# A change to a kernel

A Trainium2 kernel in raw Bass. Each change is traced through the code before it is run; then its result is given, and at the end why.

## The inputs

The reference program's inputs, by name, type and shape:

~~~text
L0_attn_x: float32 [8, 512, 128]
L0_attn_Wq: float32 [128, 128]
L0_attn_bq: float32 [128]
L0_attn_Wk: float32 [128, 128]
L0_attn_bk: float32 [128]
L0_attn_Wv: float32 [128, 128]
L0_attn_bv: float32 [128]
L0_attn_Wo: float32 [128, 128]
L0_attn_bo: float32 [128]
L0_ffn_Wqkv: float32 [6, 128, 3072]
L0_ffn_q_scale: float32 [6, 64]
L0_ffn_k_scale: float32 [6, 64]
L0_ffn_Wo: float32 [6, 1024, 128]
L0_ffn_ln_g: float32 [6, 128]
L0_ffn_ln_b: float32 [6, 128]
L0_ffn_W1: float32 [6, 128, 682]
L0_ffn_b1: float32 [6, 682]
L0_ffn_W2: float32 [6, 341, 128]
L0_ffn_b2: float32 [6, 128]
L1_attn_Wq: float32 [128, 128]
L1_attn_bq: float32 [128]
L1_attn_Wk: float32 [128, 128]
L1_attn_bk: float32 [128]
L1_attn_Wv: float32 [128, 128]
L1_attn_bv: float32 [128]
L1_attn_Wp: float32 [128, 128]
L1_attn_bp: float32 [128]
L1_ffn_W_r: float32 [128, 128]
L1_ffn_W_k: float32 [128, 128]
L1_ffn_W_v: float32 [128, 128]
L1_ffn_mu_r: float32 [128]
L1_ffn_mu_k: float32 [128]
~~~

## The kernel

This version passes the check below. Parts that the changes do not touch are left out, as marked.

~~~python
import math
from contextlib import ExitStack, contextmanager
import numpy as np
import concourse.bass as bass
from concourse import mybir
F32 = mybir.dt.float32
BF16 = mybir.dt.bfloat16
I32 = mybir.dt.int32
ALU = mybir.AluOpType
ACT = mybir.ActivationFunctionType
AX = mybir.AxisListType
D = 128
NB = 8
T = 512
NT = T // 128
LN_EPS = 1e-5
H = 16
HD = D // H
# ... lines 19 to 23 left out
DH = 64
# ... lines 25 to 27 left out
NC = 4
CH = H // NC
# ... lines 30 to 32 left out
MASKED = -1e37
# ... lines 34 to 42 left out
    def next(self, sem, n=1):
        count = self.used.get(sem.name, (sem, 0))[1] + n
        self.used[sem.name] = (sem, count)
        return count
# ... lines 47 to 74 left out
        last = nc.vector.scalar_tensor_tensor(out=y, in0=t, scalar=1.5, in1=y, op0=ALU.add, op1=ALU.mult)
# ... lines 76 to 78 left out
def layernorm_pass(nc, name, C, sem, src, xc, sq, dst_parts, arrived=None, added=None, loads=None, fills=None):
    with ExitStack() as ctx:
        def sb(n, shape, dt=F32):
            return ctx.enter_context(nc.sbuf_tensor(f"{name}_{n}", shape, dt))
# ... lines 83 to 109 left out
                nc.tensor.matmul(mean_ps[b % 2][:], C["inv"][:], src[:, b, :], start=True, stop=True).then_inc(mean_ready, 1)
# ... lines 111 to 135 left out
        def _(v):
            tally = Tally()
            def add(b):
# ... lines 139 to 149 left out
            nc.vector.tensor_scalar(var[:], var_ps[:], LN_EPS, None, ALU.add).then_inc(step, 1)
# ... lines 151 to 157 left out
def attention_pass(nc, name, C, x, w, rope, x_in=None, added=None):
    wq_d, bqkv_d, wk_d, wv_d, bv_d, wo_d, bo_d = w
    with ExitStack() as ctx:
        def sb(n, shape, dt=F32):
            return ctx.enter_context(nc.sbuf_tensor(f"{name}_{n}", shape, dt))
        sem = ctx.enter_context(semaphore_set(nc, name))
# ... lines 164 to 173 stand in the diff
        parts = sb("parts", [D, SPLIT, 2, T], BF16)
        left = sb("left", [D, 2, T])
        qs = [sb(f"qs{i}", [ROWS, H, T], BF16) for i in range(2)]
        ks = [sb(f"ks{i}", [ROWS, H, T], BF16) for i in range(2)]
        vt = [sb(f"vt{i}", [D, NT, H, VW]) for i in range(2)]
# ... lines 179 to 189 left out
        loaded_pe, loaded_act, loaded_dve = sem("wpe"), sem("wact"), sem("wdve")
        loaded_pool = sem("wpool")
        filled = sem("filled")
        arrived = None if x_in is None else [sem(f"x{i}") for i in range(4)]
        def loads(sp):
            if x_in is not None:
                for i in range(4):
                    sp.dma_start(x[:, 2 * i:2 * i + 2, :], x_in[:, 2 * i:2 * i + 2, :]).then_inc(arrived[i], 16)
            for dst, src in ((wq, wq_d), (wk, wk_d), (wv, wv_d), (wo, wo_d)):
# ... lines 199 to 205 stand in the diff
            sp.dma_start(bv[:], bv_d.partition_broadcast(D)).then_inc(loaded_dve, 16)
        def fills(pool):
            done = Tally()
            for i in range(2):
                nc.gpsimd.memset(ks[i][64:ROWS], 1.0).then_inc(filled, 1)
                pool.wait_ge(filled, done.next(filled))
                nc.gpsimd.memset(vt[i][:], 0.0).then_inc(filled, 1)
                pool.wait_ge(filled, done.next(filled))
                nc.gpsimd.memset(vt[i][:, :, :, HD:HD + 1], 1.0).then_inc(filled, 1)
                pool.wait_ge(filled, done.next(filled))
        layernorm_pass(nc, f"{name}_ln", C, sem, x, lambda b: xn[:, b, :], qk, lambda b: [(slice(0, D), xn[:, b, :])],
                       arrived=None if x_in is None else [arrived[b // 2] for b in range(NB)], added=added, loads=loads, fills=fills)
        pair = [ctx.enter_context(nc.psum_tensor(f"{name}_pair{i}", [D, 2, T], F32)) for i in range(2)]
        st = [ctx.enter_context(nc.psum_tensor(f"{name}_st{i}", [D, T], F32)) for i in range(3)]
        op = ctx.enter_context(nc.psum_tensor(f"{name}_o", [D, T], F32))
        xs_ready = sem("xs")
# ... lines 222 to 226 left out
        turned = sem("turned")
# ... lines 228 to 235 left out
        s_ready = sem("sready")
# ... lines 237 to 248 left out
        wo_ready = sem("wor")
        rows_used = sem("rowsused")
# ... lines 251 to 257 stand in the diff
            unit(1, 2, 1, 0, None)
            with eng.Fori(0, NB // 2 - 2) as i:
# ... lines 260 to 266 left out
        def _(sp):
            def unit(par, s, m, e, f):
                seen = Tally()
                def load_heads(half, p):
                    h = slice(8 * half, 8 * half + 8)
                    for i in range(SPLIT):
                        r = i * SPLIT * HD
                        sp.dma_start(ks[p][r:r + SPLIT * HD, h, :],
                                     scratch[p][1].rearrange("j (e h) t -> (j e) h t", e=HD)[:, h, :]).then_inc(qs_full[half], 16)
                        for j in range(SPLIT):
                            r = (i * SPLIT + j) * HD
                            sp.dma_start(qs[p][r:r + HD, h, :],
                                         scratch[p][0, i].rearrange("(e h) t -> e h t", e=HD)[:, h, :]).then_inc(qs_full[half], 16)
# ... lines 280 to 341 left out
        def _(act):
            act.wait_ge(loaded_act, 16)
            def unit(par, s, m, e, f):
# ... lines 345 to 360 left out
                for n in range(H):
# ... lines 362 to 368 left out
                    if n == (2 if rope is None else 1) and m is not None:
                        nc.scalar.activation(xs[:], xn[:, m, :], ACT.Copy).then_inc(xs_ready, 1)
                    if n == 3 and f is not None:
                        act.wait_ge(of_ps, seen.next(of_ps))
                        nc.scalar.activation(of[:], pair[0][:, 0, :], ACT.Copy).then_inc(of_ready, 1)
                    if n == QK_STEP and s is not None:
                        act.wait_ge(proj_ready, seen.next(proj_ready))
                        nc.scalar.activation(qk[:, 0, :], pair[0][:, 0, :], ACT.Identity, bias=bqk[:, 0:1])
                        nc.scalar.activation(qk[:, 1, :], pair[0][:, 1, :], ACT.Identity, bias=bqk[:, 1:2]).then_inc(qk_ready, 1)
# ... lines 378 to 386 left out
                seen.next(pv_done, before + (H - 2 if e is not None else 0))
                seen.settle(act)
# ... lines 389 to 395 stand in the diff
                    v.wait_ge(otr_ready, seen.next(otr_ready))
                    o = pair[1][:, 0, :].rearrange("p (t r c) -> p t r c", t=NT, r=4)
                    nc.vector.reciprocal(rsum[:], o[:, :, :, HD]).then_inc(dve_step, 1)
                    v.wait_ge(dve_step, seen.next(dve_step))
                    nc.vector.tensor_tensor(ot[:, :, 4 * HD * g:4 * HD * (g + 1)].rearrange("p t (r e) -> p t r e", r=4),
                                            o[:, :, :, 0:HD], rsum[:].unsqueeze(3).to_broadcast([D, NT, 4, HD]),
                                            ALU.mult).then_inc(pair_dve[1], 1)
# ... lines 403 to 412 left out
                def maxima(n, i):
# ... lines 414 to 420 stand in the diff
                    if m is not None:
# ... lines 422 to 424 left out
                    if m is not None and n == 3:
                        v.wait_ge(v_ready, seen.next(v_ready))
                        nc.vector.tensor_tensor(vt[par][:, :, :, 0:HD], pair[1][:, 0, :].rearrange("p (k h e) -> p k h e", k=NT, e=HD),
                                                bv[:].rearrange("p (h e) -> p h e", e=HD).unsqueeze(1).to_broadcast([D, NT, H, HD]),
                                                ALU.add).then_inc(pair_dve[1], 1)
                    if f is not None and n == 4:
                        v.wait_ge(wo_ready, seen.next(wo_ready))
                        nc.vector.scalar_tensor_tensor(out=x[:, f, :], in0=pair[1][:, 0, :], scalar=bo[:, 0:1], in1=x[:, f, :],
# ... lines 433 to 442 stand in the diff
                        maxima(n, 1)
                    if s is not None and n == split_slots[0]:
                        ready = qk_ready if rope is None else rotated
                        v.wait_ge(ready, seen.next(ready))
                    if s is not None:
                        for k, slot in enumerate(split_slots):
                            if slot == n:
                                split(k)
                seen.settle(v)
# ... lines 452 to 458 stand in the diff
                before = 0 if f is None else 4
                def read(i):
                    if due[i] is not None:
                        pe.wait_ge(due[i], seen.next(due[i]))
                    due[i] = None
                def claim(i, released_by):
                    read(i)
                    due[i] = released_by
# ... lines 467 to 480 left out
                def maxima(n, i):
# ... lines 482 to 486 left out
                    last.then_inc(s_ready, 1)
# ... lines 488 to 491 left out
                        last = nc.tensor.transpose(pair[1][:, 0, 128 * t:128 * t + 128], oe[:, 128 * t:128 * t + 128], C["ident"][:])
# ... lines 493 to 501 left out
                for n in range(H):
# ... lines 503 to 529 left out
                    if n == 4 and f is not None:
                        if m is None:
                            read(0)
                        claim(1, pair_dve[1])
# ... lines 534 to 546 stand in the diff
                        pv(n - 1, 1 - par, before + 4 * n)
                    if n == 1 and e is not None:
# ... lines 549 to 554 left out
                            last = nc.tensor.transpose(pair[0][:, 0, 128 * t:128 * t + 128], ot[:, t, :], C["ident"][:])
                        last.then_inc(of_ps, 1)
                    if n == QK_STEP and s is not None:
                        claim(0, pair_act)
                        nc.tensor.matmul(pair[0][:, 0, :], wq[:], xn[:, s, :], start=True, stop=True)
                        nc.tensor.matmul(pair[0][:, 1, :], wk[:], xn[:, s, :], start=True, stop=True).then_inc(proj_ready, 1)
# ... lines 561 to 574 left out
def local_stack(nc, C, xs, x, x_kept, A):
    with ExitStack() as ctx:
        def sb(n, shape, dt=F32):
            return ctx.enter_context(nc.sbuf_tensor(f"l_{n}", shape, dt))
# ... lines 579 to 581 left out
        wo, w1, w2 = sb("wo", [D, INNER // D, D]), sb("w1", [D, 2 * DI]), sb("w2", [D, 3, D])
        vec = sb("vec", [D, NVEC])
# ... lines 584 to 591 stand in the diff
        sq = [sb(f"sq{a}", [D, 2, T]) for a in range(2)]
        sqs = [sb(f"sqs{a}", [D, T]) for a in range(2)]
        qn, kn = sb("qn", [D, 2, T]), sb("kn", [D, 2, T])
        kbd = [sb(f"kbd{i}", [D, 2, KC]) for i in range(2)]
        norm = sb("norm", [D, NT * 2 * CH + NT])
# ... lines 597 to 600 left out
        NSS = NT * 2 * CH
# ... lines 602 to 608 left out
        va_all = sb("va", [D, NC, NT, CH * DH])
        va = [va_all[:, c] for c in range(NC)]
        ot = sb("ot", [D, INNER // D, T])
        xcn, fsq = sb("xcn", [D, T]), sb("fsq", [D, T])
        xng, xnf = fsq, xc
# ... lines 614 to 620 stand in the diff
        wqkv_full, qkvec_full, pbd_full = ([sem(f"{n}{i}") for i in range(2)] for n in ("wqkv_full", "qkvec_full", "pbd_full"))
        def load_early(sp, p, l):
            sp.dma_start(wqkv[p][:], A["wqkv"][l]).then_inc(wqkv_full[p], 16)
            sp.dma_start(qkvec[p][:], A["vec"][l][:, 0:4]).then_inc(qkvec_full[p], 16)
        def load_late(sp, l):
            sp.dma_start(wo[:], A["wo"][l]).then_inc(S["late_pe"], 16)
            sp.dma_start(w1[:], A["w1"][l]).then_inc(S["late_pe"], 16)
            sp.dma_start(w2[:], A["w2"][l]).then_inc(S["late_pe"], 16)
            sp.dma_start(vec[:], A["vec"][l]).then_inc(S["late_dve"], 16)
            sp.dma_start(vec_act[:], A["vec"][l]).then_inc(S["late_act"], 16)
        def loads(sp):
            sp.dma_start(x_kept, x[:]).then_inc(S["kept"], 16)
            sp.dma_start(p[:].rearrange("p a b -> p (a b)"), A["mask"]).then_inc(S["mask_full"], 16)
            sp.dma_start(block4[:], A["block4"]).then_inc(S["consts_pe"], 16)
            sp.dma_start(tab[:], A["tab"]).then_inc(S["consts_dve"], 16)
# ... lines 636 to 638 left out
        def fills(pool):
            done = Tally()
            nc.gpsimd.memset(xs[64:128, :, 0:1], 0.0).then_inc(S["filled"], 1)
# ... lines 642 to 648 stand in the diff
                pool.wait_ge(S["filled"], done.next(S["filled"]))
            for i in range(2):
                nc.gpsimd.memset(pbd[i][:], 0.0).then_inc(S["filled"], 1)
                pool.wait_ge(S["filled"], done.next(S["filled"]))
            pool.wait_ge(S["mask_full"], 16)
            nc.gpsimd.tensor_copy(mask[:], p[:].rearrange("p a b -> p (a b)").rearrange("p (a b) -> p a b", a=2)).then_inc(S["filled"], 1)
            pool.wait_ge(S["filled"], done.next(S["filled"]))
# ... lines 656 to 658 left out
        layernorm_pass(nc, "b_ln", C, sem, x, lambda b: centred_tokens[:, T * b:T * b + T], sq[0], skewed, loads=loads, fills=fills)
        R = [ctx.enter_context(nc.psum_tensor(f"l_r{i}", [D, 2, T], F32)) for i in range(4)]
# ... lines 661 to 676 left out
        def live(c, lag, b, prev):
            return b is not None if c >= lag else prev is not None
        @block.sync
        def _(sp):
            def body(par, l, start, b, prev):
# ... lines 682 to 687 left out
                for c in range(NC):
                    if live(c, 3, b, prev):
                        sp.wait_ge(S["pbd_free"], seen.next(S["pbd_free"]))
                        sp.wait_ge(S["pt_ready"], seen.next(S["pt_ready"]))
                        band, turned = pbd[c % 2], pt[c % 2]
# ... lines 693 to 713 left out
        def _(pool):
            def body(par, l, start, b, prev):
# ... lines 716 to 730 left out
                for c in range(NC):
# ... lines 732 to 738 left out
                    if b is not None:
                        pool.wait_ge(S["sq_ready"], seen.next(S["sq_ready"]))
                        nc.gpsimd.tensor_tensor(sqs[0][:], sq[0][:, 0, :], sq[0][:, 1, :], ALU.add)
                        nc.gpsimd.tensor_tensor(sqs[1][:], sq[1][:, 0, :], sq[1][:, 1, :], ALU.add).then_inc(S["sq_sum"], 1)
                        nc.gpsimd.engine_nop().then_inc(S["sq_free"], 1)
                        for a in range(2):
                            pool.wait_ge(S["rq_ready"], seen.next(S["rq_ready"]))
                            nc.gpsimd.tensor_tensor(u[buf][:, 2 * a, :], t[a][:, 0, :], t[a][:, 3, :], ALU.subtract)
                            nc.gpsimd.tensor_tensor(u[buf][:, 2 * a + 1, :], t[a][:, 2, :], t[a][:, 1, :], ALU.add).then_inc(S["ra_ready"], 1)
                    if c == NC - 1:
                        seen.settle(pool)
                    if live(c, 2, b, prev):
                        pool.wait_ge(S["rec_ready"], seen.next(S["rec_ready"]))
                        nc.gpsimd.tensor_tensor(p[:], p[:], srec[:].unsqueeze(2).to_broadcast([D, NT * CH, 2 * WIN]),
                                                ALU.mult).then_inc(S["pn_ready"], 1)
                seen.settle(pool)
            layers(pool, body)
# ... lines 756 to 761 stand in the diff
                if start and prev is not None:
                    act.sem_inc(S["late_act"], -16)
                if b is not None:
                    nc.scalar.activation(xc[:], xs[:, b, 0:T], ACT.Copy).then_inc(S["xc_ready"], 1)
                def seeds(lo, hi, wanted, ready):
# ... lines 767 to 781 stand in the diff
                        act.drain().then_inc(S["sq_ready"], 1)
                    if has_var:
                        act.wait_ge(S["centred"], seen.next(S["centred"]))
                        nc.scalar.activation(fsq[:], xcn[:], ACT.Square).then_inc(S["fsq_ready"], 1)
                    if has_ss and c == 3:
# ... lines 787 to 792 stand in the diff
                        act.drain().then_inc(S["r2_act"], 1)
                    def expand():
                        act.wait_ge(S["rn_ready"], seen.next(S["rn_ready"]))
                        nc.scalar.activation(rnx[:], rn[:, 0:NSS].unsqueeze(2).to_broadcast([D, NSS, HALF]), ACT.Copy)\
                            .then_inc(S["rnx_ready"], 1)
                    def place_upper_band():
                        act.wait_ge(S["pt_ready_act"], seen.next(S["pt_ready_act"]))
# ... lines 800 to 815 left out
                    if has_var:
                        act.wait_ge(S["xng_ready"], seen.next(S["xng_ready"]))
# ... lines 818 to 823 stand in the diff
                        cc = (c - 3) % NC
                        nc.scalar.activation(ot[:, 2 * cc:2 * cc + 2, :], R[1][:], ACT.Copy).then_inc(S["ot_ready"], 1)
                    if c == 3 and prev is not None:
# ... lines 827 to 839 stand in the diff
                seen = Tally()
# ... lines 841 to 849 left out
                def rotate(a):
# ... lines 851 to 860 left out
                    nc.vector.engine_nop().then_inc(S["r0_dve"] if a == 0 else S["r1_dve"], 1)
                def transpose_p(c):
                    if live(c, 3, b, prev):
                        v.wait_ge(S["pt_free"], seen.next(S["pt_free"]))
                        v.wait_ge(S["pn_ready"], seen.next(S["pn_ready"]))
                        nc.vector.transpose(pt[c % 2][:].rearrange("p a u i -> p u a i"),
                                            p[:].rearrange("p u (a j) -> p u a j", a=2)).then_inc(S["pt_ready"], 1)
                        nc.vector.engine_nop().then_inc(S["pt_ready_act"], 1)
                for c in range(NC):
# ... lines 870 to 873 left out
                    def read_norm():
                        v.wait_ge(S["ss_ready"], seen.next(S["ss_ready"]))
                        nc.vector.tensor_scalar(norm[:, 0:NSS], R[3][:, 0, 0:NSS], 1e-24, None, ALU.max).then_inc(S["norm_ready"], 1)
                        nc.vector.engine_nop().then_inc(S["norm_read"], 1)
# ... lines 878 to 880 left out
                    if c == 3 and prev is not None:
                        v.wait_ge(S["wo_ready"], seen.next(S["wo_ready"]))
                        nc.vector.tensor_tensor(xs[0:64, prev, 0:T], xs[0:64, prev, 0:T], R[2][0:64, 0, :], ALU.add).then_inc(S["step"], 1)
                        nc.vector.tensor_tensor(xs[64:128, prev, 1:T + 1], xs[64:128, prev, 1:T + 1], R[2][64:128, 0, :],
                                                ALU.add).then_inc(S["x_ready"], 1)
                        v.wait_ge(S["step"], seen.next(S["step"]))
                        v.wait_ge(S["mean_ready"], seen.next(S["mean_ready"]))
                        nc.vector.tensor_tensor(xcn[:], xs[:, prev, 0:T], R[2][:, 1, :], ALU.subtract).then_inc(S["centred"], 1)
                    if c == 3 and has_ss:
                        read_norm()
                    if has_var:
                        v.wait_ge(S["var_ready"], seen.next(S["var_ready"]))
                        nc.vector.tensor_scalar(norm[:, NSS:], R[3][:, 1, 0:NT], LN_EPS, None, ALU.add).then_inc(S["normv_ready"], 1)
                        nc.vector.engine_nop().then_inc(S["normv_read"], 1)
# ... lines 895 to 897 left out
                    if has_var:
                        v.wait_ge(S["bc_ready"], seen.next(S["bc_ready"]))
                        nc.vector.scalar_tensor_tensor(out=xng[:], in0=xcn[:], scalar=vec[:, 4:5], in1=R[2][:, 0, :],
                                                       op0=ALU.mult, op1=ALU.mult).then_inc(S["xng_ready"], 1)
                    if live(c, 2, b, prev):
                        v.wait_ge(S["s_ready"], seen.next(S["s_ready"]))
                        sc = R[3][:].rearrange("p a b -> p (a b)").rearrange("p (u k) -> p u k", k=2 * WIN)
                        nc.vector.tensor_reduce(out=smax[:], in_=sc, op=ALU.max, axis=AX.X).then_inc(S["step"], 1)
# ... lines 906 to 912 stand in the diff
                                                R[0][:, 1 - a, :].unsqueeze(1).to_broadcast([D, 2, T]), ALU.mult).then_inc(S[ready], 1)
                        nc.vector.engine_nop().then_inc(S["r0_dve_b"], 1)
# ... lines 915 to 920 left out
                    if live(c, 2, b, prev):
                        v.wait_ge(S["p_ready"], seen.next(S["p_ready"]))
                        nc.vector.tensor_reduce(out=ssum[:], in_=p[:], op=ALU.add, axis=AX.X).then_inc(S["step"], 1)
                        v.wait_ge(S["step"], seen.next(S["step"]))
                        nc.vector.reciprocal(srec[:], ssum[:]).then_inc(S["rec_ready"], 1)
                    if has_ss and c < 3:
                        scale_by_norm(0)
                    if c == 3:
                        if prev is not None:
# ... lines 930 to 936 stand in the diff
                            v.wait_ge(S["f_ready"], seen.next(S["f_ready"]))
                            nc.vector.scalar_tensor_tensor(out=xs[0:64, prev, 0:T], in0=R[2][0:64, 0, :], scalar=vec[0:64, 8:9],
                                                           in1=xs[0:64, prev, 0:T], op0=ALU.add, op1=ALU.add)
                            nc.vector.scalar_tensor_tensor(out=xs[64:128, prev, 1:T + 1], in0=R[2][64:128, 0, :], scalar=vec[64:128, 8:9],
                                                           in1=xs[64:128, prev, 1:T + 1], op0=ALU.add, op1=ALU.add).then_inc(S["ffn_done"], 1)
# ... lines 942 to 948 left out
        def _(pe):
# ... lines 950 to 956 stand in the diff
                    if prev is not None:
# ... lines 958 to 960 left out
                def read(i):
                    for n in due[i]:
                        pe.wait_ge(S[n], seen.next(S[n]))
                    due[i] = []
                def claim(i, *released_by):
                    read(i)
                    due[i] = list(released_by)
                def output_products(first, last):
                    for j in range(first, last):
                        product = nc.tensor.matmul(R[2][:, 0, :], wo[:, j, :], ot[:, j, :], start=(j == 0), stop=(j == INNER // D - 1),
                                                   skip_group_check=True)
                    return product
                for c in range(NC):
                    pv_before = live(c - 1, 3, b, prev) if c else prev is not None
                    has_ss, has_var = live(c, 1, b, prev), c == 3 and prev is not None
                    def sums_of_squares():
                        claim(3)
                        pe.wait_ge(S["sq_sum"], seen.next(S["sq_sum"]))
                        for k in range(NT):
# ... lines 980 to 988 stand in the diff
                        for half in range(2):
                            o = 2 * D * c + D * half
                            for n in due[0][:1]:
                                pe.wait_ge(S[n], seen.next(S[n]))
                            due[0] = due[0][1:]
# ... lines 994 to 996 left out
                    elif pv_before:
                        pe.drain().then_inc(S["pbd_free"], 1)
                        pe.drain().then_inc(S["pt_free"], 1)
# ... lines 1000 to 1008 left out
                    if c == 3 and prev is not None:
                        pe.wait_ge(S["x_ready"], seen.next(S["x_ready"]))
                        nc.tensor.matmul(R[2][:, 1, :], C["inv"][:], xs[:, prev, 0:T], start=True, stop=True).then_inc(S["mean_ready"], 1)
                    if c == 3 and has_ss:
                        sums_of_squares()
                    if has_var:
                        if not has_ss:
                            claim(3)
# ... lines 1017 to 1023 stand in the diff
                        if c == 0:
                            pe.wait_ge(S["xc_ready"], seen.next(S["xc_ready"]))
                        claim(2, "r2_act")
                        for k in range(NT):
                            o = 2 * INNER + CH * DH * c
                            last = nc.tensor.matmul(R[2][:, k // 2, 256 * (k % 2):256 * (k % 2) + 256], xc[:, 128 * k:128 * k + 128],
                                                    wqkv[par][:, o:o + CH * DH], start=True, stop=True)
                            if k < 2 and pv_before:
# ... lines 1032 to 1042 stand in the diff
                                    for pair in range(2):
                                        W, heads = 4 * g + w, slice(64 * pair, 64 * pair + 64)
                                        last = nc.tensor.matmul(R[3][32 * w:32 * w + 32, pair, 128 * g:128 * g + 128],
# ... lines 1046 to 1048 left out
                        last.then_inc(S["s_ready"], 1)
# ... lines 1050 to 1072 left out
                    if live(c, 3, b, prev):
# ... lines 1074 to 1077 left out
                        for bank in range(CH // 2):
                            for g in range(NT):
                                span = NT + 1 if g < NT - 1 else NT
                                for side in range(2):
                                    h, q = 2 * bank + side, 64 * side
                                    o = ((bank * NT + g) * 2 + side) * WIN
                                    last = nc.tensor.matmul(R[1][q:q + 64, bank, 128 * g:128 * g + WIN * span], va[cc][:, g, DH * h:DH * h + DH],
                                                            pbd[c % 2][:, 0:span, o:o + WIN], start=(g == 0), stop=(g == NT - 1),
                                                            skip_group_check=True)
                        last.then_inc(S["pv_ready"], 1)
                    if c == 3 and prev is not None:
# ... lines 1089 to 1096 stand in the diff
                                                 stop=True).then_inc(S["a_ready" if half else "g_ready"], 1)
                            o += n
                        seen.settle(pe)
                        for i, n in enumerate(FCH):
                            pe.wait_ge(S["h_ready"], seen.next(S["h_ready"]))
                            last = nc.tensor.matmul(R[2][:, 0, :], w2[0:n, i, :], hid[i][0:n, :], start=(i == 0), stop=(i == 2))
# ... lines 1103 to 1109 stand in the diff
                    for i in range(4):
                        read(i)
                seen.settle(pe)
            layers(pe, body, hinted=True)
def gated_mix_pass(nc, C, x, wr_d, wk_d, wv_d, mu_d, out):
    with ExitStack() as ctx:
        def sb(n, shape, dt=F32):
            return ctx.enter_context(nc.sbuf_tensor(f"d_{n}", shape, dt))
        sem = ctx.enter_context(semaphore_set(nc, "d"))
        xn = sb("xn", [D, NB, T + 1])
# ... lines 1120 to 1122 left out
        prev = [[sb(f"prev{p}{a}", [D, T]) for a in range(2)] for p in range(2)]
# ... lines 1124 to 1127 left out
        w_pe, w_pool, filled = sem("wpe"), sem("wpool"), sem("filled")
        prev_ready, mix_ready, r_ready, k_ready = sem("prev"), sem("mix"), sem("r"), sem("k")
# ... lines 1130 to 1135 left out
        def fills(pool):
            done = Tally()
            nc.gpsimd.memset(xn[:, :, 0:1], 0.0).then_inc(filled, 1)
# ... lines 1139 to 1213 left out
def make_constants(nc, C):
    with ExitStack() as ctx:
# ... lines 1216 to 1218 left out
        def _(pool):
            nc.gpsimd.memset(C["ident"][:], 0.0).then_inc(step, 1)
# ... lines 1221 to 1224 left out
def model(nc, A, out):
    with ExitStack() as ctx:
        C = {"ident": ctx.enter_context(nc.sbuf_tensor("ident", [D, D], F32)),
             "inv": ctx.enter_context(nc.sbuf_tensor("inv", [D, D], F32))}
# ... lines 1229 to 1232 left out
        xs = ctx.enter_context(nc.sbuf_tensor("xs", [D, NB, T + 1], F32))
        x = ctx.enter_context(nc.sbuf_tensor("x", [D, NB, T], F32))
        def stack_result(b):
            return [(slice(0, 64), xs[0:64, b, 0:T]), (slice(64, 128), xs[64:128, b, 1:T + 1])]
# ... lines 1237 to 1243 stand in the diff
    freqs = np.arange(n, dtype=np.float32)[:, None] * inv[None, :].astype(np.float32)
    return np.cos(freqs).astype(np.float32), np.sin(freqs).astype(np.float32)
def layouts(inputs):
    g = {k: np.asarray(v) for k, v in inputs.items()}
    col = lambda *v: np.ascontiguousarray(np.stack(v, axis=-1))
    a = {"x": np.ascontiguousarray(g["L0_attn_x"].reshape(NB * T, D).T)}
    by_place = np.arange(D).reshape(H, HD).T.reshape(-1)
    for n, p in ((0, "L0_attn_"), (1, "L1_attn_")):
        a[f"L{n}_wq"], a[f"L{n}_wk"], a[f"L{n}_wv"] = g[p + "Wq"][:, by_place], g[p + "Wk"][:, by_place], g[p + "Wv"]
        a[f"L{n}_bqk"] = col(g[p + "bq"], g[p + "bk"])[by_place]
        a[f"L{n}_bv"] = g[p + "bv"]
        a[f"L{n}_wo"] = g[p + ("Wo" if n == 0 else "Wp")]
# ... lines 1256 to 1266 stand in the diff
    a["wo"] = g["L0_ffn_Wo"].reshape(DEPTH, INNER // D, D, D).transpose(0, 2, 1, 3)
    a["w1"] = g["L0_ffn_W1"]
    w2 = np.zeros((DEPTH, 3 * D, D), np.float32)
    w2[:, :DI] = g["L0_ffn_W2"]
    a["w2"] = w2.reshape(DEPTH, 3, D, D).transpose(0, 2, 1, 3)
# ... lines 1272 to 1282 left out
    cos, sin = rope_tables(T, DH)
# ... lines 1284 to 1287 left out
    inv = (np.float32(1.0) / scale).astype(np.float32)
# ... lines 1289 to 1293 left out
    a["mask"] = np.concatenate([np.tile(m, (1, 2)) for m in tiles], axis=1).astype(np.float32) * np.float32(MASKED)
# ... lines 1295 to 1309 left out
~~~

## The check

Each version is built for the chip and then run in the instruction-level simulator with its race detector on. The run must end, and the outputs must be finite and agree with the reference within bounds. A version can fail by a data race, a semaphore race, a deadlock, NaN or inf, wrong values, a read of memory that it has not written, or a refusal by the build. The simulator fills memory that was never written with NaN and refuses most reads of bytes that still belong to an earlier tile.

## Change 1, to the kernel above

~~~diff
--- before.py
+++ after.py
@@ -164,10 +164,12 @@
         xn = sb("xn", [D, NB, T])
         wq, wk, wv, wo = sb("wq", [D, D]), sb("wk", [D, D]), sb("wv", [D, D]), sb("wo", [D, D])
         bqk = sb("bqk", [D, 2])
+        if rope is not None:
+            wq_pair, wk_pair, bqk_pair = sb("wqp", [D, D]), sb("wkp", [D, D]), sb("bqkp", [D, 2])
         bo = sb("bo", [D, 1])
         bv = sb("bv", [D, D])
         if rope is not None:
-            cos, sin, turn = sb("cos", [D, T]), sb("sin", [D, T]), sb("turn", [D, D])
+            cos, sin = sb("cos", [D, T]), sb("sin", [D, T])
             rs = sb("rs", [D, 2, T])
         xs = sb("xs", [D, T])
         qk = sb("qk", [D, 2, T])
@@ -199,7 +201,9 @@
                 sp.dma_start(dst[:], src).then_inc(loaded_pe, 16)
             sp.dma_start(bqk[:], bqkv_d).then_inc(loaded_act, 16)
             if rope is not None:
-                sp.dma_start(turn[:], rope[2]).then_inc(loaded_pe, 16)
+                sp.dma_start(wq_pair[:], rope[2]).then_inc(loaded_pe, 16)
+                sp.dma_start(wk_pair[:], rope[3]).then_inc(loaded_pe, 16)
+                sp.dma_start(bqk_pair[:], rope[4]).then_inc(loaded_dve, 16)
                 sp.dma_start(sin[:], rope[1]).then_inc(loaded_dve, 16)
                 sp.dma_start(cos[:], rope[0]).then_inc(loaded_pool, 16)
             sp.dma_start(bo[:], bo_d).then_inc(loaded_dve, 16)
@@ -251,7 +255,8 @@
         rparts_free = sem("rpfree")
         block = ctx.enter_context(nc.Block())
         SC = HD ** -0.5
-        QK_STEP, ROWS_STEP = (4, 9) if rope is None else (5, 8)
+        QK_STEP, ROWS_STEP = (4, 9) if rope is None else (4, 8)
+        PAIR_STEP = 2
         def program(eng, unit):
             unit(1, 0, None, None, None)
             unit(0, 1, 0, None, None)
@@ -389,7 +394,7 @@
             program(act, unit)
         @block.vector
         def _(v):
-            v.wait_ge(loaded_dve, 32 if rope is None else 48)
+            v.wait_ge(loaded_dve, 32 if rope is None else 64)
             def unit(par, s, m, e, f):
                 seen = Tally()
                 def normalise(g):
@@ -414,7 +419,7 @@
                     v.wait_ge(s_ready, seen.next(s_ready))
                     nc.vector.tensor_reduce(out=nmax[:, n, 2 * i:2 * i + 2], in_=pair[i][:], op=ALU.max,
                                             axis=AX.X, negate=True).then_inc(pair_dve[i], 1)
-                split_slots = (4, 5, 6, 7, 8) if rope is None else (8, 8, 9, 9, 9)
+                split_slots = (4, 5, 6, 7, 8) if rope is None else (6, 7, 7, 8, 9)
                 for n in range(H):
                     if n == H - 2:
                         seen.settle(v)
@@ -433,10 +438,11 @@
                                                        op0=ALU.add, op1=ALU.add).then_inc(pair_dve[1], 1)
                     if e is not None and n in (5, 9, 13):
                         normalise(n // 4 - 1)
-                    if s is not None and rope is not None and n == 6:
+                    if s is not None and rope is not None and n == PAIR_STEP:
                         v.wait_ge(turned, seen.next(turned))
                         for a in range(2):
-                            last = nc.vector.tensor_tensor(rs[:, a, :], pair[1][:, a, :], sin[:], ALU.mult)
+                            last = nc.vector.scalar_tensor_tensor(out=rs[:, a, :], in0=pair[1][:, a, :], scalar=bqk_pair[:, a:a + 1],
+                                                                  in1=sin[:], op0=ALU.add, op1=ALU.mult)
                         last.then_inc(sin_ready, 1)
                         v.drain().then_inc(pair_dve[1], 1)
                     if m is not None:
@@ -452,7 +458,7 @@
             program(v, unit)
         @block.tensor
         def _(pe):
-            pe.wait_ge(loaded_pe, 64 if rope is None else 80)
+            pe.wait_ge(loaded_pe, 64 if rope is None else 96)
             due = {0: None, 1: None}
             def unit(par, s, m, e, f):
                 seen = Tally()
@@ -534,13 +540,10 @@
                         nc.tensor.matmul(pair[1][:, 0, :], wo[:], of[:], start=True, stop=True).then_inc(wo_ready, 1)
                     if n in (5, 9, 13) and e is not None:
                         transposed_output()
-                    if n == 6 and rope is not None and s is not None:
-                        if m is None:
-                            read(0)
+                    if n == PAIR_STEP and rope is not None and s is not None:
                         claim(1, pair_dve[1])
-                        for a in range(2):
-                            last = nc.tensor.matmul(pair[1][:, a, :], turn[:], qk[:, a, :], start=True, stop=True)
-                        last.then_inc(turned, 1)
+                        nc.tensor.matmul(pair[1][:, 0, :], wq_pair[:], xn[:, s, :], start=True, stop=True)
+                        nc.tensor.matmul(pair[1][:, 1, :], wk_pair[:], xn[:, s, :], start=True, stop=True).then_inc(turned, 1)
                     if n == 0 and f is not None:
                         pv(H - 1, par, 4)
                     if n > 0 and e is not None:
@@ -584,8 +587,8 @@
         vec_act = sb("vec_act", [D, NVEC])
         tab = sb("tab", [D, 4, T])
         mask = sb("mask", [D, 2, T], BF16)
-        ident16 = sb("ident16", [D, D], BF16)
         block4 = sb("block4", [D, CH])
+        zeros = sb("zeros", [D, 2, NT * 2 * CH])
         xc = sb("xc", [D, T])
         t = [x[:, 4 * a:4 * a + 4, :] for a in range(2)]
         u = [sb(f"u{i}", [D, 4, T]) for i in range(2)]
@@ -614,7 +617,7 @@
         hid = [fsq, xcn, sb("hid2", [D, T])]
         names = ("late_pe late_act late_dve late_free wqkv_free qkvec_free consts_pe consts_dve xc_ready q_dve q_act k_dve k_act v_act sq_free "
                  "r2_act r0_dve r1_dve r3_dve rq_ready ra_ready sq_sum sq_ready ss_ready norm_read norm_ready seed_ready rn_ready var_ready normv_read normv_ready seedv_ready rnv_ready rnx_ready b_ready r0_dve_b "
-                 "qn_ready kn_ready kbd_full s_ready t_ready p_ready rec_ready pn_ready pt_ready pt_ready_act pt_free pbd_free "
+                 "mask_placed r3_touched r3_cleared qn_ready kn_ready kbd_full s_ready t_ready p_ready rec_ready pn_ready pt_ready pt_ready_act pt_free pbd_free "
                  "va_ready pv_ready ot_ready wo_ready x_ready mean_ready centred fsq_ready bc_ready xng_ready "
                  "xnf_ready g_ready a_ready gelu_ready h_ready f_ready ffn_done step pstep kept fetched mask_full filled").split()
         S = {n: sem(n) for n in names}
@@ -642,7 +645,7 @@
             pool.wait_ge(S["filled"], done.next(S["filled"]))
             nc.gpsimd.memset(seed_bias[:], BITS_BIAS).then_inc(S["filled"], 1)
             pool.wait_ge(S["filled"], done.next(S["filled"]))
-            nc.gpsimd.tensor_copy(ident16[:], C["ident"][:]).then_inc(S["filled"], 1)
+            nc.gpsimd.memset(zeros[:], 0.0).then_inc(S["filled"], 1)
             pool.wait_ge(S["filled"], done.next(S["filled"]))
             for i in range(2):
                 nc.gpsimd.memset(kbd[i][:], 0.0).then_inc(S["filled"], 1)
@@ -756,6 +759,8 @@
         @block.scalar
         def _(act):
             act.sem_inc(S["sq_free"], 1)
+            act.wait_ge(S["r3_touched"], 2)
+            nc.scalar.activation(R[3][:, :, 0:NSS], zeros[:], ACT.Copy).then_inc(S["r3_cleared"], 1)
             nc.scalar.preload_act_table_set("exp_and_others")
             def body(par, l, start, b, prev):
                 seen = Tally()
@@ -767,15 +772,22 @@
                     act.wait_ge(wanted, seen.next(wanted))
                     nc.scalar.activation(seed[:, lo:hi], norm[:, lo:hi].bitcast(I32), ACT.Exp, bias=seed_bias[:],
                                          scale=BITS_TO_LOG).then_inc(ready, 1)
+                def place_mask():
+                    nc.scalar.activation(R[3][:], mask[:], ACT.Copy).then_inc(S["mask_placed"], 1)
                 for c in range(NC):
                     has_ss, has_var = live(c, 1, b, prev), c == 3 and prev is not None
                     if has_ss and c < 3:
                         seeds(0, NSS, S["norm_ready"], S["seed_ready"])
+                        if not live(c, 2, b, prev):
+                            nc.scalar.activation(R[3][:, :, 0:NSS], zeros[:], ACT.Copy).then_inc(S["r3_cleared"], 1)
                     if b is not None:
                         act.wait_ge(S["sq_free"], seen.next(S["sq_free"]))
                         for half in range(2):
                             act.wait_ge(S["q_act"], seen.next(S["q_act"]))
                             nc.scalar.activation(sq[0][:, half, :], R[0][:, half, :], ACT.Square).then_inc(S["q_dve"], 1)
+                    if c < 3 and live(c, 2, b, prev):
+                        place_mask()
+                    if b is not None:
                         for half in range(2):
                             act.wait_ge(S["k_act"], seen.next(S["k_act"]))
                             nc.scalar.activation(sq[1][:, half, :], R[1][:, half, :], ACT.Square).then_inc(S["k_dve"], 1)
@@ -787,6 +799,8 @@
                         seeds(0, NSS, S["norm_ready"], S["seed_ready"])
                     if has_var:
                         seeds(NSS, NSS + NT, S["normv_ready"], S["seedv_ready"])
+                    if c == 3 and live(c, 2, b, prev):
+                        place_mask()
                     def copy_v():
                         act.wait_ge(S["v_act"], seen.next(S["v_act"]))
                         nc.scalar.activation(va[c], R[2][:].rearrange("p a (k f) -> p (a k) f", k=2), ACT.Copy).then_inc(S["va_ready"], 1)
@@ -818,6 +832,8 @@
                         nc.scalar.activation(xnf[:], xng[:], ACT.Identity, bias=vec_act[:, 9:10]).then_inc(S["xnf_ready"], 1)
                     if live(c, 2, b, prev):
                         act.wait_ge(S["t_ready"], seen.next(S["t_ready"]))
+                        if b is not None:
+                            nc.scalar.activation(R[3][:, :, 0:NSS], zeros[:], ACT.Copy).then_inc(S["r3_cleared"], 1)
                         nc.scalar.activation(p[:], p[:], ACT.Exp, scale=QK_SCALE).then_inc(S["p_ready"], 1)
                     if live(c, 3, b, prev):
                         act.wait_ge(S["pv_ready"], seen.next(S["pv_ready"]))
@@ -827,13 +843,14 @@
                         seen.settle(act)
                         for i, n in enumerate(FCH):
                             act.wait_ge(S["g_ready"], seen.next(S["g_ready"]))
-                            nc.scalar.activation(hid[i][0:n, :], R[(2, 3, 0)[i]][0:n, 0, :], ACT.Gelu,
+                            nc.scalar.activation(hid[i][0:n, :], R[(2, 1, 0)[i]][0:n, 0, :], ACT.Gelu,
                                                  bias=vec_act[0:n, 10 + i:11 + i]).then_inc(S["gelu_ready"], 1)
                         nc.scalar.preload_act_table_set("exp_and_others")
                 seen.settle(act)
             layers(act, body)
         @block.vector
         def _(v):
+            nc.vector.memset(zeros[:], 0.0)
             v.wait_ge(S["consts_dve"], 16)
             unread = {"ra": 0}
             def body(par, l, start, b, prev):
@@ -906,7 +923,8 @@
                         v.wait_ge(S["step"], seen.next(S["step"]))
                         nc.vector.tensor_tensor(p[:], sc, smax[:].unsqueeze(2).to_broadcast([D, NT * CH, 2 * WIN]),
                                                 ALU.subtract).then_inc(S["t_ready"], 1)
-                        nc.vector.engine_nop().then_inc(S["r3_dve"], 1)
+                        if b is None:
+                            nc.vector.engine_nop().then_inc(S["r3_dve"], 1)
                     def scale_by_norm(a):
                         dst, ready = ((qn, "qn_ready"), (kn, "kn_ready"))[a]
                         nc.vector.tensor_tensor(dst[:], u[par1][:, 2 * a:2 * a + 2, :],
@@ -930,7 +948,7 @@
                             for i, n in enumerate(FCH):
                                 v.wait_ge(S["a_ready"], seen.next(S["a_ready"]))
                                 v.wait_ge(S["gelu_ready"], seen.next(S["gelu_ready"]))
-                                nc.vector.scalar_tensor_tensor(out=hid[i][0:n, :], in0=R[(2, 3, 0)[i]][0:n, 1, :],
+                                nc.vector.scalar_tensor_tensor(out=hid[i][0:n, :], in0=R[(2, 1, 0)[i]][0:n, 1, :],
                                                                scalar=vec[0:n, 5 + i:6 + i], in1=hid[i][0:n, :],
                                                                op0=ALU.add, op1=ALU.mult).then_inc(S["h_ready"], 1)
                             seen.settle(v)
@@ -950,7 +968,9 @@
             pe.sem_inc(S["pbd_free"], 2)
             pe.sem_inc(S["pt_free"], 2)
             pe.wait_ge(S["consts_pe"], 16)
-            due = {0: [], 1: [], 2: [], 3: []}
+            for bank in range(2):
+                nc.tensor.matmul(R[3][:, bank, :], C["inv"][:], xs[:, bank, 0:T], start=True, stop=True).then_inc(S["r3_touched"], 1)
+            due = {0: [], 1: [], 2: [], 3: ["r3_cleared"]}
             def body(par, l, start, b, prev):
                 seen = Tally()
                 if start:
@@ -980,9 +1000,9 @@
                             for a in range(2):
                                 o = (k * 2 + a) * CH
                                 last = nc.tensor.matmul(R[3][:, 0, o:o + CH], sqs[a][:, 128 * k:128 * k + 128], block4[:],
-                                                        start=True, stop=True)
+                                                        start=False, stop=True, skip_group_check=True)
                         last.then_inc(S["ss_ready"], 1)
-                        due[3] = ["norm_read"]
+                        due[3] = ["norm_read"] if live(c, 2, b, prev) else ["norm_read", "r3_cleared"]
                     if has_ss and c < 3:
                         sums_of_squares()
                     if b is not None:
@@ -1017,7 +1037,7 @@
                         pe.wait_ge(S["fsq_ready"], seen.next(S["fsq_ready"]))
                         for k in range(NT):
                             last = nc.tensor.matmul(R[3][:, 1, k:k + 1], fsq[:, 128 * k:128 * k + 128], C["inv"][:, 0:1],
-                                                    start=True, stop=True)
+                                                    start=(b is None), stop=True, skip_group_check=True)
                         last.then_inc(S["var_ready"], 1)
                         due[3] = due[3] + ["normv_read"]
                     if b is not None:
@@ -1032,11 +1052,10 @@
                                 last.then_inc(S["pt_free" if k else "pbd_free"], 1)
                         last.then_inc(S["v_act"], 1)
                     if live(c, 2, b, prev):
-                        claim(3, "r3_dve")
+                        claim(3, "r3_cleared" if b is not None else "r3_dve")
                         pe.wait_ge(S["qn_ready"], seen.next(S["qn_ready"]))
                         pe.wait_ge(S["kbd_full"], seen.next(S["kbd_full"], 2 * CH * 16))
-                        for bank in range(2):
-                            nc.tensor.matmul(R[3][:, bank, :], ident16[:], mask[:, bank, :], start=True, stop=False, skip_group_check=True)
+                        pe.wait_ge(S["mask_placed"], seen.next(S["mask_placed"]))
                         for g in range(NT):
                             for half in range(2):
                                 for w in range(4):
@@ -1089,8 +1108,8 @@
                         pe.wait_ge(S["xnf_ready"], seen.next(S["xnf_ready"]))
                         o = 0
                         for i, n in enumerate(FCH):
-                            r = R[(2, 3, 0)[i]]
-                            claim((2, 3, 0)[i])
+                            r = R[(2, 1, 0)[i]]
+                            claim((2, 1, 0)[i])
                             for half in ((1, 0) if i == len(FCH) - 1 else (0, 1)):
                                 w = o if half else DI + o
                                 nc.tensor.matmul(r[0:n, half, :], w1[:, w:w + n], xnf[:], start=True,
@@ -1103,7 +1122,7 @@
                         last.then_inc(S["f_ready"], 1)
                         due[2] = ["ffn_done"]
                     if c == 3 and prev is None:
-                        for i in (0, 2, 3):
+                        for i in (0, 1, 2):
                             read(i)
                         due[2] = ["ffn_done"]
                 if b is None:
@@ -1237,7 +1256,7 @@
         attention_pass(nc, "a0", C, x, [A[k] for k in ("L0_wq", "L0_bqk", "L0_wk", "L0_wv", "L0_bv", "L0_wo", "L0_bo")], None, x_in=x_in)
         local_stack(nc, C, xs, x, x_kept, A)
         attention_pass(nc, "a1", C, x, [A[k] for k in ("L1_wq", "L1_bqk", "L1_wk", "L1_wv", "L1_bv", "L1_wo", "L1_bo")],
-                       (A["cos1"], A["sin1"], A["turn1"]), added=stack_result)
+                       (A["cos1"], A["sin1"], A["L1_wq_pair"], A["L1_wk_pair"], A["L1_bqk_pair"]), added=stack_result)
         gated_mix_pass(nc, C, x, A["d_wr"], A["d_wk"], A["d_wv"], A["d_mu"], x_out)
 def rope_tables(n, width):
     inv = np.float32(1.0) / np.float32(10000.0) ** (np.arange(0, width, 2, dtype=np.float32) / np.float32(width))
@@ -1256,11 +1275,12 @@
         a[f"L{n}_bo"] = g[p + ("bo" if n == 0 else "bp")].reshape(D, 1)
     cos, sin = rope_tables(T, HD)
     a["cos1"] = np.repeat(np.repeat(cos, 2, axis=1).T, H, axis=0)
-    a["sin1"] = np.repeat(np.repeat(sin, 2, axis=1).T, H, axis=0)
-    turn = np.zeros((D, D), np.float32)
-    for i in range(0, D, 2):
-        turn[i + 1, i], turn[i, i + 1] = -1.0, 1.0
-    a["turn1"] = turn[by_place][:, by_place]
+    sign = np.where(np.arange(HD) % 2 == 0, np.float32(-1.0), np.float32(1.0))
+    a["sin1"] = np.repeat((np.repeat(sin, 2, axis=1) * sign).T, H, axis=0)
+    partner = np.arange(D).reshape(HD // 2, 2, H)[:, ::-1].reshape(-1)
+    for n in ("L1_wq", "L1_wk"):
+        a[n + "_pair"] = a[n][:, partner]
+    a["L1_bqk_pair"] = a["L1_bqk"][partner]
     w = g["L0_ffn_Wqkv"]
     qk = w[:, :, :2 * INNER].reshape(DEPTH, D, 2, NC, CH, 2, HALF).transpose(0, 1, 2, 3, 5, 4, 6).reshape(DEPTH, D, 2 * INNER)
     a["wqkv"] = np.concatenate([qk, w[:, :, 2 * INNER:]], axis=2)
~~~

### Trace

1. The diff, hunk by hunk.
- Attention buffers: `turn` goes; `wq_pair`, `wk_pair`, `bqk_pair` arrive.
- Loads: two pair weights on `loaded_pe`, `bqk_pair` on `loaded_dve`.
- `QK_STEP` 5 to 4 with rope; `PAIR_STEP = 2`; waits 48 to 64 and 80 to 96; new `split_slots`.
- DVE pair product moves to n == 2 and adds a bias. PE fills pair[1] from `xn` instead of `qk`.
- Local stack: `ident16` goes; `zeros` [D, 2, 32] arrives; three semaphores `mask_placed`, `r3_touched`, `r3_cleared`.
- Pool fill of `zeros`; ACT start clears R[3]; `place_mask`; more clears; FFN bank R[3] to R[1].
- DVE start: a memset of `zeros`. `r3_dve` only when b is None.
- PE start: two touch matmuls on R[3]; sums, variance and scores use start=False or conditional starts.
- Host side: signed `sin1`, permuted pair weights and bias.

2. Load counts. PE takes wq, wk, wv, wo and two pairs: 6 × 16 = 96. DVE takes `bqk_pair`, `sin`, `bo`, `bv`: 64. Both equal the new constants. Space: attention gains 1024 + 8 − 512 = 520 bytes per partition. In the local stack `ident16` frees 256 bytes and `zeros` takes 2·32·4 = 256.

3. Is the rotation still right without `turn`? Before, `turn` sent row i+1 to i with −1 and row i to i+1 with +1. Now `partner` swaps the two members of each pair in the (HD//2, 2, H) layout, and `sign` is −1 at even places. The product is (W_pair·xn + b_pair)·sin·sign, with `bqk_pair` added per partition before the multiply. The values agree.

4. Can `rs` be overwritten at n == 2 while its old value is in use? DVE waits for `rotated` at `split_slots[0]` = 6 of the preceding unit, which follows the consumer of `rs`. The consumer's own lines are left out. pair[1] at n == 2 is claimed by `claim(1, pair_dve[1])` and released by `v.drain().then_inc(pair_dve[1], 1)`, one for one. The relative PE order against `maxima` is in left-out lines; nothing printed contradicts it. `scalar_tensor_tensor` has one PSUM tensor input, `in0`, which VectorE allows.

5. R[3] seeding. The Trainium skill's PSUM page states that ACT writes neither set nor clear `has_written`, and a matmul without `first_mm` adds where the bit is set. Are the bits set? The two touch matmuls with start=True cover all 512 columns of both banks, so yes. ACT then waits `r3_touched` >= 2, both completions, before writing zeros to columns 0:32.

6. First body, b set, prev None. At c = 1 the sums do `claim(3)`, which reads the initial `r3_cleared`. Then due[3] becomes norm_read and r3_cleared, since `live(1, 2)` is False; ACT clears after `seeds`, which waited `norm_ready`. At c = 2 the sums wait for both, then due is norm_read; ACT places the mask after `seeds`; PE waits norm_read and `mask_placed`, then adds scores. After `t_ready` ACT clears again and releases `r3_cleared`. The next sums meet it at c = 3, so the chain closes by count.

7. Variance at c == 3 with b set writes bank 1 columns 0:4 with start=False onto zeros; `place_mask` comes after the `seedv` step, which waits `normv_ready`. With b None, start=True clears bank 1's bits. Would later scores lose the mask? In that body scores run only for c = 0 and 1, before c == 3, because `live(2, 2)` is False. Line `if start and prev is not None` shows layers running on without a drain between them, so b None appears to belong to the final body; the `layers` text is left out.

8. FFN on R[1]. `claim(1)` comes before its matmuls; ACT and DVE both index (2, 1, 0); PE waits `h_ready` for each chunk before finishing, so R[1] is read out before its next use.

9. Who writes `zeros`, and is each write ordered before each read? The Pool writes it in `fills`, inside `layernorm_pass`, with `then_inc(S["filled"], 1)` and a wait after it, before the main block of the stack. There is a second writer: the Vector program opens with `nc.vector.memset(zeros[:], 0.0)`. It carries no increment.

10. The first reader is ACT's opening `nc.scalar.activation(R[3][:, :, 0:NSS], zeros[:], ACT.Copy)`. ACT's earlier lines are `act.sem_inc(S["sq_free"], 1)` and `act.wait_ge(S["r3_touched"], 2)`. Does `r3_touched` carry the memset? Its increments come from the PE's two touch matmuls. Before those, the PE does `sem_inc` on its own account and `pe.wait_ge(S["consts_pe"], 16)`, which a DMA from the loads raises. No DVE instruction lies on that path.

11. Could another line order them? The DVE's `wait_ge(S["consts_dve"], 16)` follows the memset and is not something ACT waits on. ACT's first wait on a DVE result is `norm_ready`, inside the body, after the opening copy. The engines run independently and synchronise only through semaphores, as the Trainium skill's overview states. So DVE's write and ACT's read of the same 256 bytes per partition have no ordering. Equal contents make the values harmless, but the accesses still conflict. Later reads of `zeros` follow a DVE semaphore (`norm_ready`, `t_ready`), so only the opening one is exposed.

12. Weighing. Arithmetic, counts, seeding and banks hold on the printed lines. The unordered pair in steps 9 to 11 exists on every run, whatever the timing, and values would come out right, so no value fault precedes it. The forecast is a data race on `zeros` between the Vector memset and the Scalar copy at the start of the local stack.

Verdict before the run: it fails with a data race (chance of passing: 5 in 100).

### Result

The version failed with a data race.

~~~text
RaceCondition: Single-core race (core 0)
READ(l_zeros) without proper synchronization with prior op WRITE(l_zeros) which is DVE instruction #441, but this READ is only synchronized with DVE instructions through #440.
Prior Instruction I-8020 : DVE Memset out=[dt.float32@l_zeros_set:[[64, 128], [1, 64]]] mode=Const constant=0 
Current Instruction I-6866 : ACT Activation wait:S[l_r3_touched]>=2 out=[dt.float32@l_r3_set:[[1024, 128], [512, 2], [1, 32]]] in=[dt.float32@l_zeros_set:[[64, 128], [1, 64]], 0, 1, 0] func=ActivationFunctionType.Copy  update:S[l_r3_cleared]++1
~~~

## Trying a fix

Steps 9 to 11 found it: the prior write, DVE Memset I-8020 (#441), is `nc.vector.memset(zeros[:], 0.0)`; the read is ACT's I-6866, covered only through #440. The Pool already fills `zeros`; dropping the redundant memset removes the conflict without another semaphore.

~~~diff
--- before.py
+++ after.py
@@ -851,5 +851,4 @@
         @block.vector
         def _(v):
-            nc.vector.memset(zeros[:], 0.0)
             v.wait_ge(S["consts_dve"], 16)
             unread = {"ra": 0}
~~~

With the memset gone, the only printed write of `zeros` is the Pool's, made in `fills` during the layernorm pass that precedes the main block, so ACT's opening copy reads finished zeros. No count or space changes, since the memset raised no semaphore. The remaining risk is a second fault in the `r3_cleared` and `mask_placed` chain that the early stop hid; its printed counts close, so a pass is likely. Chance of passing: 91 in 100.

The patched version passed the check.

The patched version passed, so the checker accepts the Pool fill as ordered before the opening copy; it was not run on a chip. The patch cures the fault with no added order and gives up only the second zeroing; the change's aims stay. No printed line shows the slip elsewhere. No hunk was tested alone, and the forecast's closing of the `r3_cleared` chain also rested on the left-out `layers`.

## Why change 1 failed

The deciding rule is in the Trainium skill's overview: engines run in parallel and synchronise only through semaphores. Before the change there was no `zeros`; `ident16`, filled at the same place, had the Pool copy as its only printed writer, inside the earlier layernorm pass.

On a chip the values would likely be unharmed: the buffer already held 0.0 and the memset writes 0.0, so the copy reads zero in either order. Not run there; the objection is the checker's.

The trace in hindsight. The forecast was right, and steps 9 to 11 decided it.

Step 4 rested on left-out lines for the consumer of `rs` and the order on pair[1]; step 7 guessed where the body with b None stands, since `layers` is left out; step 9 took the end of the layernorm pass as ordering. The patched version passed with every other hunk kept, which settles these doubts for the checker, not for a chip.

To carry over. When a change adds a write of a buffer on one engine, check for each read of it on another engine that a wait ahead of the read, directly or through other engines, cannot pass until the write is done, or that the write waits until the read is done; equal values do not supply the order.
